# Start-up blanking of the stacked query and key buffers, redistributed between the vector and pool engines

A Trainium2 kernel in raw Bass, reviewed for correctness before it was run.

## The reference

~~~python
import numpy as np
import jax
import jax.numpy as jnp
def _softmax(x, axis=-1):
    return jax.nn.softmax(x, axis=axis)
def _gelu(x):
    return jax.nn.gelu(x, approximate=True)
def _silu(x):
    return jax.nn.silu(x)
def _sigmoid(x):
    return jax.nn.sigmoid(x)
def _layernorm(x, axis=-1, eps=1e-05):
    m = jnp.mean(x, axis=axis, keepdims=True)
    v = jnp.var(x, axis=axis, keepdims=True)
    return (x - m) / jnp.sqrt(v + eps)
def _scatter_add(tgt, idx, src, axis=0):
    return tgt.at[idx].add(src)
def _segment_sum(src, seg, n):
    return jax.ops.segment_sum(src, seg, n)
kernel_name = 'mk_seq_preln_d1_jaxref_r8_f59ed2'
def setup_inputs(seed: int=0):
    np.random.seed(seed)
    _w = jnp.asarray
    def _L0_attn_setup():
        import jax, jax.numpy as jnp
        import numpy as np
        NUM_HEADS = 16
        def _stablemax3_s(x):
            pos = 1.0 + x * (1.0 + 0.5 * x * (1.0 + x / 3.0))
            neg = 1.0 / (1.0 - x * (1.0 - 0.5 * x * (1.0 - x / 3.0)))
            return jnp.where(x >= 0, pos, neg)
        def stablemax3(logits, axis=-1):
            logits = logits - jnp.max(logits, axis=axis, keepdims=True)
            s = _stablemax3_s(logits)
            return s / jnp.sum(s, axis=axis, keepdims=True)
        key = jax.random.key(seed)
        k1, k2, k3 = jax.random.split(key, 3)
        B, S, D = (2, 256, 128)
        x = jax.random.normal(k1, (B, S, D), dtype=jnp.float32)
        w_qkv = jax.random.normal(k2, (3 * D, D), dtype=jnp.float32) * 0.02
        w_out = jax.random.normal(k3, (D, D), dtype=jnp.float32) * 0.02
        b_out = jnp.zeros((D,), dtype=jnp.float32)
        return {'x': x, 'w_qkv': w_qkv, 'w_out': w_out, 'b_out': b_out}
    _L0_attn_in = _L0_attn_setup()
    def _L0_ffn_setup():
        import jax, jax.numpy as jnp
        import numpy as np
        B, S, D, F, E, K = (4, 256, 128, 512, 4, 2)
        key = jax.random.key(seed)
        k = jax.random.split(key, 6)
        x = jax.random.normal(k[0], (B, S, D), jnp.float32)
        router_w = jax.random.normal(k[1], (D, E), jnp.float32) * D ** (-0.5)
        router_b = jnp.zeros((E,), jnp.float32)
        w1 = jax.random.normal(k[2], (E, D, F), jnp.float32) * 0.02
        w3 = jax.random.normal(k[3], (E, D, F), jnp.float32) * 0.02
        w2 = jax.random.normal(k[4], (E, F, D), jnp.float32) * 0.02
        return {'x': x, 'router_w': router_w, 'router_b': router_b, 'w1': w1, 'w3': w3, 'w2': w2}
    _L0_ffn_in = _L0_ffn_setup()
    _d = {'L0_attn_x': _L0_attn_in['x'], 'L0_attn_w_qkv': _L0_attn_in['w_qkv'], 'L0_attn_w_out': _L0_attn_in['w_out'], 'L0_attn_b_out': _L0_attn_in['b_out'], 'L0_ffn_router_w': _L0_ffn_in['router_w'], 'L0_ffn_router_b': _L0_ffn_in['router_b'], 'L0_ffn_w1': _L0_ffn_in['w1'], 'L0_ffn_w3': _L0_ffn_in['w3'], 'L0_ffn_w2': _L0_ffn_in['w2']}
    _x0 = _d['L0_attn_x']
    _d['L0_attn_x'] = jax.random.normal(jax.random.fold_in(jax.random.key(seed), 1), (32, 256, 128), dtype=_x0.dtype)
    del _x0
    return _d
def reference(L0_attn_x, L0_attn_w_qkv, L0_attn_w_out, L0_attn_b_out, L0_ffn_router_w, L0_ffn_router_b, L0_ffn_w1, L0_ffn_w3, L0_ffn_w2):
    def _L0_attn_ref(x, w_qkv, w_out, b_out):
        import jax, jax.numpy as jnp
        import numpy as np
        NUM_HEADS = 16
        def _stablemax3_s(x):
            pos = 1.0 + x * (1.0 + 0.5 * x * (1.0 + x / 3.0))
            neg = 1.0 / (1.0 - x * (1.0 - 0.5 * x * (1.0 - x / 3.0)))
            return jnp.where(x >= 0, pos, neg)
        def stablemax3(logits, axis=-1):
            logits = logits - jnp.max(logits, axis=axis, keepdims=True)
            s = _stablemax3_s(logits)
            return s / jnp.sum(s, axis=axis, keepdims=True)
        B, S, D = x.shape
        H = NUM_HEADS
        hd = D // H
        scale = hd ** (-0.5)
        qkv = x @ w_qkv.T
        qkv = qkv.reshape(B, S, 3, H, hd)
        qkv = jnp.transpose(qkv, (2, 0, 3, 1, 4))
        q, k, v = (qkv[0], qkv[1], qkv[2])
        attn = jnp.einsum('bhsd,bhtd->bhst', q, k) * scale
        attn = stablemax3(attn, axis=-1)
        out = jnp.einsum('bhst,bhtd->bhsd', attn, v)
        out = jnp.transpose(out, (0, 2, 1, 3)).reshape(B, S, D)
        return out @ w_out.T + b_out
    def _L0_ffn_ref(x, router_w, router_b, w1, w3, w2):
        import jax, jax.numpy as jnp
        import numpy as np
        B, S, D, F, E, K = (4, 256, 128, 512, 4, 2)
        b, s, d = x.shape
        T = b * s
        e = router_w.shape[1]
        xf = x.reshape(T, d)
        logits = xf @ router_w + router_b
        probs = jax.nn.softmax(logits, axis=-1)
        top_p, top_i = jax.lax.top_k(probs, K)
        top_p = top_p / jnp.sum(top_p, axis=-1, keepdims=True)
        gates = jnp.zeros((T, e), xf.dtype).at[jnp.arange(T)[:, None], top_i].add(top_p)
        h = jax.nn.silu(jnp.einsum('td,edf->etf', xf, w1)) * jnp.einsum('td,edf->etf', xf, w3)
        expert_out = jnp.einsum('etf,efd->etd', h, w2)
        out = jnp.einsum('te,etd->td', gates, expert_out)
        return out.reshape(b, s, d)
    x = L0_attn_x
    x = x + _L0_attn_ref(_layernorm(x, axis=-1), L0_attn_w_qkv, L0_attn_w_out, L0_attn_b_out)
    x = x + _L0_ffn_ref(_layernorm(x, axis=-1), L0_ffn_router_w, L0_ffn_router_b, L0_ffn_w1, L0_ffn_w3, L0_ffn_w2)
    return x
_drawn_inputs = setup_inputs
def setup_inputs(seed=0):
    import zlib
    import numpy as np
    out = dict(_drawn_inputs(seed))
    spreads = {'L0_attn_b_out': (0.0, 0.1), 'L0_ffn_router_b': (0.0, 0.8)}
    factors = {'L0_attn_w_qkv': 8.0,
     'L0_attn_w_out': 8.0,
     'L0_ffn_router_w': 8.0,
     'L0_ffn_w1': 6.373,
     'L0_ffn_w3': 6.343,
     'L0_ffn_w2': 6.352}
    for name, (base, spread) in spreads.items():
        noise = np.random.default_rng([zlib.crc32(name.encode()), seed]).standard_normal(out[name].shape)
        drawn = base * np.exp(spread * noise) if base else spread * noise
        out[name] = jnp.asarray(drawn.astype(out[name].dtype))
    for name, factor in factors.items():
        out[name] = (out[name] * factor).astype(out[name].dtype)
    return out
~~~

## The kernel before

This version passed the check below.

Parts that the change does not touch are left out, as marked.

~~~python
import concourse.bass as bass
from concourse import mybir
from contextlib import ExitStack
def attention_then_experts_kernel(nc: bass.Bass, x: bass.AP, w_qkv: bass.AP, w_out: bass.AP, b_out: bass.AP,
                                  router_w: bass.AP, router_b: bass.AP, w1: bass.AP, w3: bass.AP, w2: bass.AP,
                                  out: bass.AP):
    F32 = mybir.dt.float32
    F32R = mybir.dt.float32r
    ALU = mybir.AluOpType
    ACT = mybir.ActivationFunctionType
    AX = mybir.AxisListType
    B, S, D = x.shape
    E, _, F = w1.shape
    H = 16
    HD = D // H
    SCALE = float(HD) ** -0.5
    EPS = 1e-5
    C = S // 128
    G = H // 4
    FB = F // 128
    NB = E * FB
    U = G * C
    MROW = 96
    KROWS = MROW + 2
    UP = NB // 2
    scratch = nc.dram_tensor("qk_scratch", [4, 128, S], F32).ap()
# ... lines 27 to 29 left out
    with ctx:
        def sb(name, shape, dt=F32):
            return ctx.enter_context(nc.sbuf_tensor(name, shape, dt))
        def sem(name):
            return ctx.enter_context(nc.semaphore(name))
# ... lines 35 to 96 left out
        sc = ctx.enter_context(nc.psum_tensor("sc", [128, 2, 4 * S], F32))
        up_a = ctx.enter_context(nc.psum_tensor("up_a", [128, 2 * S], F32))
        up_b = ctx.enter_context(nc.psum_tensor("up_b", [128, 2 * S], F32))
        pv = ctx.enter_context(nc.psum_tensor("pv", [128, 2, S], F32))
        misc = ctx.enter_context(nc.psum_tensor("misc", [128, 512], F32))
# ... lines 102 to 106 left out
        consts_v = sem("consts_v")
        blank = [sem(f"blank{i}") for i in range(2)]
        split_ok = sem("split_ok")
        wT_full = sem("wT_full")
        proj_ok = sem("proj_ok")
        x_loaded = sem("x_loaded")
        xr_loaded = sem("xr_loaded")
        xres_ok = sem("xres_ok")
        agg_ok = sem("agg_ok")
        var_ok = sem("var_ok")
        lnv_ok = sem("lnv_ok")
        rstd0_ok = sem("rstd0_ok")
        newton_step = sem("newton_step")
        rstd_ok = sem("rstd_ok")
        xn_ok = sem("xn_ok")
        xn2_ok = sem("xn2_ok")
        xnT_full = sem("xnT_full")
        xnT_ok = sem("xnT_ok")
        qk_full = sem("qk_full")
        qk_out = sem("qk_out")
        qk_hi_ok = sem("qk_hi_ok")
        qk_ok = sem("qk_ok")
        v_full = sem("v_full")
        v_ok = sem("v_ok")
        qk_stored = sem("qk_stored")
        stacked = [sem(f"stacked{i}") for i in range(2)]
        s_full = sem("s_full")
        s_used = sem("s_used")
        mT_full = sem("mT_full")
        m_hi_ok = sem("m_hi_ok")
        m_ok = sem("m_ok")
        m_stacked = [[sem(f"m_stacked{h}{i}") for i in range(2)] for h in range(2)]
        w_full = sem("w_full")
        sq_ok = sem("sq_ok")
        poly_ok = sem("poly_ok")
        ln_ok = sem("ln_ok")
        p_ok = sem("p_ok")
        pv_full = sem("pv_full")
        o_ok0 = sem("o_ok0")
        o_ok1 = sem("o_ok1")
        oq_full = sem("oq_full")
        den_ok = sem("den_ok")
        attn_ok = sem("attn_ok")
        attnT_full = sem("attnT_full")
        attnT_ok = sem("attnT_ok")
        res_full = sem("res_full")
        y_ok = sem("y_ok")
        xn2T_full = sem("xn2T_full")
        xn2_out = sem("xn2_out")
        xn2_hi_ok = sem("xn2_hi_ok")
        xn2_lo_ok = sem("xn2_lo_ok")
        lg_full = sem("lg_full")
        lg_ok = sem("lg_ok")
        shift_ok = sem("shift_ok")
        exp_ok = sem("exp_ok")
        top_ok = sem("top_ok")
        compared = sem("compared")
        rank_step = sem("rank_step")
        gates_ok = sem("gates_ok")
        a_full = sem("a_full")
        silu_ok = sem("silu_ok")
        b_full = sem("b_full")
        hid_ok = sem("hid_ok")
        down_full = sem("down_full")
        acc_ok = sem("acc_ok")
        stored = [sem(f"stored{i}") for i in range(2)]
        RANK = 2 + E.bit_length() - 1
        GATE = 4
        def no(i, off):
            return 2 * i + off
        def has(i, off):
            return not isinstance(i, int) or 0 <= no(i, off) < B
        def after(eng, s, count):
            if not isinstance(count, int) or count > 0:
                eng.wait_ge(s, count)
        def pair_count(i, off, each):
            return (i + off // 2 + 1) * each
        def over_batches(eng, half_a, half_b):
            for n in range(-2, 4):
                half_a(n // 2, n % 2)
                half_b(n // 2, n % 2)
            with eng.Fori(2, B // 2 - 1) as i:
                for off in range(2):
                    half_a(i, off)
                    half_b(i, off)
            for n in range(B - 2, B + 2):
                half_a(n // 2, n % 2)
                half_b(n // 2, n % 2)
        def blank_stacks(eng, par):
            eng.memset(q_stack[par][0:MROW].bitcast(F32), 0.0).then_inc(blank[par], 1)
            eng.memset(k_stack[par][0:MROW].bitcast(F32), 0.0).then_inc(blank[par], 1)
            eng.wait_ge(blank[par], 2)
            eng.memset(k_stack[par][MROW:KROWS].bitcast(F32), 1.0).then_inc(blank[par], 1)
            eng.wait_ge(blank[par], 3)
        block = ctx.enter_context(nc.Block())
        @block.sync
        def _(sp):
            sp.dma_start(poly[:, 4, 0:3 * D].rearrange("p (s d) -> p s d", s=3),
                         w_qkv.rearrange("(s o) d -> o s d", s=3)).then_inc(ld_proj, 16)
            sp.dma_start(poly[:, 4, 3 * D:4 * D], w_out).then_inc(ld_proj, 16)
            def other_weights():
                sp.dma_start(b_out_all[:], row_to_all(b_out, D)).then_inc(ld_bias, 16)
                sp.dma_start(router_b_all[:], row_to_all(router_b, E)).then_inc(ld_bias, 16)
                sp.dma_start(rw_raw[:], router_w).then_inc(ld_bias, 16)
                sp.dma_start(poly[:, 0:2, :].rearrange("p a (b f) -> p (a b) f", b=2),
                             w1.rearrange("e d f -> d e f")).then_inc(ld_experts, 16)
                sp.dma_start(poly[:, 2:4, :].rearrange("p a (b f) -> p (a b) f", b=2),
                             w3.rearrange("e d f -> d e f")).then_inc(ld_experts, 16)
                sp.dma_start(w2_sb[:], w2.rearrange("e (c p) d -> p (e c) d", p=128)).then_inc(ld_experts, 16)
            def value(v):
                if not isinstance(v, int):
                    sp.compute_val(v)
                return v
            def address(offset):
                value(offset)
                value(offset * 4)
                return offset
            def batch_at(t, offset):
                return bass.AP(t.tensor, offset, [[D, 128], [128 * D, C], [1, D]])
            def first_half(i, off):
                n = no(i, off)
                par = (off + 1) % 2
                xn_used, x_from, y_from = value(n + 2), address((n + 2) * S * D), address(n * S * D)
                split, scratch_read, w_used = value(n + 2), value(pair_count(i, off, 128)), value(U * n)
                stored_qk, res_used = value(16 * (n + 2)), value(n)
                if has(i, off + 2):
                    after(sp, xn_ok, xn_used)
                    sp.dma_start(x_in[:], batch_at(x, x_from)).then_inc(x_loaded, 16)
                if isinstance(i, int) and n == -2:
                    other_weights()
                if has(i, off + 1):
                    after(sp, qk_ok, split)
                    after(sp, stacked[1 - par], scratch_read)
                    sp.dma_start(scratch.rearrange("a p t -> p a t"),
                                 qk_split[:].rearrange("p a t -> p (a t)").rearrange(
                                     "p (a t) -> p a t", t=S).bitcast(F32)).then_inc(qk_stored, 16)
                    after(sp, w_full, w_used)
                    sp.wait_ge(qk_stored, stored_qk)
                    if isinstance(i, int) and 0 <= n + 1 < 2:
                        sp.wait_ge(blank[par], 3)
                    for stack, parts in ((q_stack, (0, 0, 2, 2)), (k_stack, (1, 3, 1, 3))):
                        for r, part in enumerate(parts):
                            sp.dma_start(stack[par][HD * r:HD * (r + 1), :, :].bitcast(F32),
                                         scratch[part].rearrange("(h d) t -> d h t", d=HD)).then_inc(stacked[par], 16)
                if has(i, off):
                    after(sp, xres_ok, res_used)
                    sp.dma_start(x_res[:], batch_at(x, y_from)).then_inc(xr_loaded, 16)
            def second_half(i, off):
                n = no(i, off)
                m_split_at, added, out_at = [value(2 * (n + 1) + h + 1) for h in range(2)], value(E * C * (n - 1)), address((n - 2) * S * D)
                if has(i, off + 1):
                    par = (off + 1) % 2
                    for h in range(2):
                        heads = slice(h * H // 2, (h + 1) * H // 2)
                        sp.wait_ge(m_ok, m_split_at[h])
                        for a in range(2):
                            sp.dma_start(q_stack[par][MROW + a:MROW + a + 1, heads, :].bitcast(F32),
                                         m_split[:, a, :].bitcast(F32)).then_inc(m_stacked[h][par], 16)
                if has(i, off - 2):
                    par = off % 2
                    sp.wait_ge(acc_ok, added)
                    sp.dma_start(batch_at(out, out_at), y_acc[par][:]).then_inc(stored[par], 16)
            over_batches(sp, first_half, second_half)
            for par in range(2):
                sp.wait_ge(stored[par], 16 * (B // 2))
        @block.gpsimd
        def _(pool):
            nc.gpsimd.memset(ident[:], 0.0).then_inc(consts_ok, 1)
            nc.gpsimd.memset(earlier[:], 1.0).then_inc(consts_ok, 1)
            nc.gpsimd.memset(eps_all[:], EPS)
            nc.gpsimd.memset(minus_half[:], -0.5)
            nc.gpsimd.memset(zero[:], 0.0)
            nc.gpsimd.memset(three_halves[:], 1.5).then_inc(consts_ok, 1)
            pool.wait_ge(consts_ok, 3)
            nc.gpsimd.affine_select(out=ident[:], in_=ident[:], compare_op=ALU.not_equal, fill=1.0, base=0,
                                    pattern=[[-1, 128]], channel_multiplier=1).then_inc(ident_ok, 1)
            nc.gpsimd.affine_select(out=earlier[:], in_=earlier[:], compare_op=ALU.is_ge, fill=0.0, base=-1,
                                    pattern=[[1, E], [-1, E]], channel_multiplier=0).then_inc(consts_ok, 1)
            pool.wait_ge(consts_ok, 4)
            def first_half(i, off):
                if has(i, off + 1):
                    m = no(i, off) + 1
                    pool.wait_ge(qk_out, m + 1)
                    after(pool, qk_stored, 16 * m)
                    nc.gpsimd.tensor_tensor(qk_split[:, 0, :], qk[:], zero[:].to_broadcast([128, 2 * S]), ALU.add).then_inc(qk_hi_ok, 1)
                    pool.wait_ge(qk_hi_ok, m + 1)
                    nc.gpsimd.tensor_tensor(qk_split[:, 1, :], qk[:], qk_split[:, 0, :].bitcast(F32),
                                            ALU.subtract).then_inc(qk_ok, 1)
                if isinstance(i, int) and no(i, off) == -1:
                    blank_stacks(pool, 1)
                if isinstance(i, int) and no(i, off) == 0:
                    pool.wait_ge(ld_bias, 16 * 3)
                if has(i, off):
                    m = no(i, off)
                    pool.wait_ge(xr_loaded, 16 * (m + 1))
                    after(pool, y_ok, C * m)
                    for c in range(C):
                        last = nc.gpsimd.tensor_tensor(x_resb[:, c, :], x_res[:, c, :], b_out_all[:], ALU.add)
                    last.then_inc(xres_ok, 1)
            def second_half(i, off):
                lo, hi = (0 if has(i, off - 1) else C), (2 * C if has(i, off + 2) else C)
                if lo < hi:
                    n = no(i, off)
                    k = n + 2
                    s = slice(lo, hi)
                    pool.wait_ge(agg_ok, k + 1)
                    nc.gpsimd.tensor_tensor(var_eps[:, s], mean_var[:, s, 1], eps_all[:, s], ALU.add).then_inc(var_ok, 1)
                    pool.wait_ge(var_ok, k + 1)
                    nc.gpsimd.tensor_tensor(half_var[:, s], var_eps[:, s], minus_half[:, s],
                                            ALU.mult).then_inc(newton_step, 1)
                    pool.wait_ge(rstd0_ok, k + 1)
                    nc.gpsimd.tensor_tensor(newton[:, s], rstd0[:, s], rstd0[:, s], ALU.mult).then_inc(newton_step, 1)
                    pool.wait_ge(newton_step, 4 * k + 2)
                    nc.gpsimd.tensor_tensor(newton[:, s], newton[:, s], half_var[:, s], ALU.mult).then_inc(newton_step, 1)
                    pool.wait_ge(newton_step, 4 * k + 3)
                    nc.gpsimd.tensor_tensor(newton[:, s], newton[:, s], three_halves[:, s],
                                            ALU.add).then_inc(newton_step, 1)
                    pool.wait_ge(newton_step, 4 * k + 4)
                    if has(i, off - 1):
                        after(pool, xn2T_full, n - 1)
                    if has(i, off + 2):
                        after(pool, xnT_full, n + 2)
                    nc.gpsimd.tensor_tensor(rstd[:, s], rstd0[:, s], newton[:, s], ALU.mult).then_inc(rstd_ok, 1)
                    nc.gpsimd.drain()
                    for t in range(lo, hi):
                        dst, src = ((xn2[:, t, :], y_acc[(off - 1) % 2][:, t, :]) if t < C
                                    else (xn[:, t - C, :], x_in[:, t - C, :]))
                        ins = nc.gpsimd.tensor_scalar(dst, src, mean_var[:, t, 0:1], rstd[:, t:t + 1], ALU.subtract,
                                                      ALU.mult)
                        if t == C - 1:
                            ins.then_inc(xn2_ok, 1)
                        if t == 2 * C - 1:
                            ins.then_inc(xn_ok, 1)
                if has(i, off - 1):
                    m = no(i, off) - 1
                    pool.wait_ge(xn2_out, m + 1)
                    after(pool, b_full, UP * m)
                    after(pool, lg_full, m)
                    nc.gpsimd.tensor_tensor(xn2_hi[:], xn2_T[:], zero[:].to_broadcast([128, S]), ALU.add).then_inc(xn2_hi_ok, 1)
                    pool.wait_ge(xn2_hi_ok, m + 1)
                    nc.gpsimd.tensor_tensor(xn2_lo[:], xn2_T[:], xn2_hi[:].bitcast(F32),
                                            ALU.subtract).then_inc(xn2_lo_ok, 1)
                    m = no(i, off) - 1
                    pool.wait_ge(compared, m + 1)
                    for c in range(C):
                        last = nc.gpsimd.tensor_tensor(equal[:, c], equal[:, c], earlier[:], ALU.mult)
                    last.then_inc(rank_step, 1)
                    pool.wait_ge(rank_step, RANK * m + 1)
                    nc.gpsimd.tensor_tensor(above[:].rearrange("p c i j -> p (c i j)"),
                                            above[:].rearrange("p c i j -> p (c i j)"),
                                            equal[:].rearrange("p c i j -> p (c i j)"),
                                            ALU.add).then_inc(rank_step, 1)
                    j, step = E // 2, 2
                    while j:
                        pool.wait_ge(rank_step, RANK * m + step)
                        dst = above[:, :, :, 0:j] if j > 1 else rank[:].unsqueeze(3)
                        nc.gpsimd.tensor_tensor(dst, above[:, :, :, 0:j], above[:, :, :, j:2 * j],
                                                ALU.add).then_inc(rank_step, 1)
                        j, step = j // 2, step + 1
            over_batches(pool, first_half, second_half)
        @block.scalar
        def _(act):
            def first_half(i, off):
                n = no(i, off)
                act.preload_act_table_set("silu_and_others")
                def square(u):
                    k = U * n + u
                    act.wait_ge(w_full, k + 1)
                    after(act, poly_ok, k - 1 if u > 1 else k - u)
                    nc.scalar.activation(w_sq[:, u % 2, :], sc[:, u % 2, :], ACT.Square).then_inc(sq_ok, 1)
                for u in range(U):
                    if 1 < u < U - 1 and has(i, off):
                        square(u)
                    if u == 2 and has(i, off + 1):
                        m, par = n + 1, (off + 1) % 2
                        act.wait_ge(v_full, m + 1)
                        act.wait_ge(consts_v, 4)
                        after(act, pv_full, G * (m - 1))
# ... lines 385 to 390 left out
                        act.wait_ge(attnT_full, m + 1)
                        after(act, res_full, m)
                        nc.scalar.copy(attn_T[:], misc[:, 0:S]).then_inc(attnT_ok, 1)
                    if has(i, off - 2):
                        k = UP * (n - 2) + u
                        act.wait_ge(a_full, k + 1)
                        after(act, hid_ok, k - 1 if u > 1 else k - u)
                        nc.scalar.activation(silu_a[:, u % 2, :], up_a[:], ACT.Silu).then_inc(silu_ok, 1)
                    if u == U - 1 and has(i, off):
                        square(u)
                    if u == 0 and has(i, off):
                        square(0)
                        square(1)
                    if u == 0 and has(i, off + 1):
                        m = n + 1
                        act.wait_ge(qk_full, m + 1)
                        after(act, qk_ok, m)
                        nc.scalar.copy(qk[:], misc[:]).then_inc(qk_out, 1)
            def second_half(i, off):
                n = no(i, off)
                act.preload_act_table_set("natural_log_exp_and_others")
                def log_of(g):
                    act.wait_ge(poly_ok, U * n + C * (g + 1))
                    nc.scalar.activation(poly[:, C * g:C * (g + 1), :], poly[:, C * g:C * (g + 1), :], ACT.Ln,
                                         bias=two[:]).then_inc(ln_ok, 1)
                def weights_of(g):
                    act.wait_ge(ln_ok, G * n + g + 1)
                    nc.scalar.activation(poly[:, C * g:C * (g + 1), :], poly[:, C * g:C * (g + 1), :], ACT.Exp,
                                         scale=-1.0).then_inc(p_ok, 1)
                if has(i, off):
                    log_of(0)
                if has(i, off):
                    log_of(1)
                lo, hi = (0 if has(i, off - 1) else C), (2 * C if has(i, off + 2) else C)
                if lo < hi:
                    k = n + 2
                    s = slice(lo, hi)
                    act.wait_ge(var_ok, k + 1)
                    nc.scalar.activation(ln_var[:, s], var_eps[:, s], ACT.Ln).then_inc(lnv_ok, 1)
                    act.wait_ge(lnv_ok, k + 1)
                    after(act, rstd_ok, k)
                    nc.scalar.activation(rstd0[:, s], ln_var[:, s], ACT.Exp, scale=-0.5).then_inc(rstd0_ok, 1)
                for g in range(G):
                    if has(i, off):
                        if 0 < g < G - 1:
                            log_of(g + 1)
                        weights_of(g)
                    if g == 1 and has(i, off - 1):
                        m = n - 1
                        act.wait_ge(xn2T_full, m + 1)
                        after(act, xn2_lo_ok, m)
                        nc.scalar.copy(xn2_T[:], misc[:, 0:S]).then_inc(xn2_out, 1)
                if has(i, off - 1):
                    m = n - 1
                    act.wait_ge(shift_ok, m + 1)
                    after(act, gates_ok, GATE * m)
                    nc.scalar.activation(exp_l[:], shifted[:], ACT.Exp).then_inc(exp_ok, 1)
            act.wait_ge(consts_v, 4)
            over_batches(act, first_half, second_half)
        @block.vector
        def _(dve):
            nc.vector.memset(two[:], 2.0).then_inc(consts_v, 1)
            for par in range(2):
                nc.vector.memset(v_pad[par][:], 0.0)
            nc.vector.memset(gates[0][:], 0.0).then_inc(consts_v, 1)
            dve.wait_ge(consts_v, 2)
            for par in range(2):
                nc.vector.memset(v_pad[par][:, :, :, HD], 1.0).then_inc(consts_v, 1)
            dve.wait_ge(wT_full, 1)
            by_part = misc[:].rearrange("p (s d) -> p s d", s=4)
            for part, factor in ((0, 1.0), (1, -SCALE), (2, 1.0), (3, 1.0)):
                nc.vector.tensor_scalar(proj_T[:, part, :], by_part[:, part, :], factor, None,
                                        ALU.mult).then_inc(proj_ok, 1)
            def split_weights(k, hi, lo, raw):
                nc.vector.tensor_copy(hi, raw).then_inc(split_ok, 1)
                dve.wait_ge(split_ok, 2 * k + 1)
                nc.vector.tensor_tensor(lo, raw, hi.bitcast(F32), ALU.subtract).then_inc(split_ok, 1)
            def split_w1():
                dve.wait_ge(ld_experts, 16 * 3)
                split_weights(0, w1_hi[:].rearrange("p e f -> p (e f)"), w1_lo[:].rearrange("p e f -> p (e f)"),
                              poly[:, 0:2, :].rearrange("p a n -> p (a n)"))
            def split_w3_and_router():
                split_weights(1, w3_hi[:].rearrange("p e f -> p (e f)"), w3_lo[:].rearrange("p e f -> p (e f)"),
                              poly[:, 2:4, :].rearrange("p a n -> p (a n)"))
                dve.wait_ge(ld_bias, 16 * 3)
                split_weights(2, rw_hi[:], rw_lo[:], rw_raw[:])
            def first_half(i, off):
                n = no(i, off)
                def hidden(u):
                    k = UP * (n - 2) + u
                    dve.wait_ge(b_full, k + 1)
                    dve.wait_ge(silu_ok, k + 1)
                    if u == 0:
                        after(dve, down_full, E * (n - 2))
                    nc.vector.tensor_tensor(hid[:, 2 * u:2 * u + 2, :].rearrange("p a t -> p (a t)"),
                                            silu_a[:, u % 2, :], up_b[:], ALU.mult).then_inc(hid_ok, 1)
                def polynomial(u):
                    k = U * n + u
                    dve.wait_ge(sq_ok, k + 1)
                    if u % C == 0:
                        after(dve, pv_full, G * (n - 1) + u // C + 1)
                    nc.vector.scalar_tensor_tensor(poly[:, u, :], w_sq[:, u % 2, :], 3.0, sc[:, u % 2, :],
                                                   ALU.add, ALU.mult).then_inc(poly_ok, 1)
                def gate_step(k):
                    m, par = n - 2, off % 2
                    if k == 0:
                        dve.wait_ge(rank_step, RANK * (m + 1))
                        dve.wait_ge(exp_ok, m + 1)
                        op = nc.vector.scalar_tensor_tensor(chosen[:], rank[:], 1.5, exp_l[:], ALU.is_lt, ALU.mult)
                    if k == 1:
                        dve.wait_ge(gates_ok, GATE * m + 1)
                        op = nc.vector.tensor_reduce(chosen_sum[:], chosen[:], AX.X, ALU.add)
                    if k == 2:
                        dve.wait_ge(gates_ok, GATE * m + 2)
                        op = nc.vector.reciprocal(chosen_r[:], chosen_sum[:])
                    if k == 3:
                        dve.wait_ge(gates_ok, GATE * m + 3)
                        op = nc.vector.tensor_tensor(gates[par][:], chosen[:],
                                                     chosen_r[:].unsqueeze(2).to_broadcast([128, C, E]), ALU.mult)
                    op.then_inc(gates_ok, 1)
                if has(i, off - 1):
                    dve.wait_ge(pv_full, G * n)
                    after(dve, oq_full, C * (n - 1))
                    nc.vector.tensor_copy(o_T[:, 2:4, :], pv[:]).then_inc(o_ok1, 1)
                if has(i, off + 1):
                    m = n + 1
                    dve.wait_ge(xnT_full, m + 1)
                    after(dve, v_full, m)
                    nc.vector.tensor_copy(xn_T[:], misc[:, 0:S]).then_inc(xnT_ok, 1)
                if isinstance(i, int) and n == -1:
                    blank_stacks(dve, 0)
                if isinstance(i, int) and n == 0:
                    split_w3_and_router()
                for u in range(U):
                    if has(i, off - 2):
                        hidden(u)
                    if has(i, off):
                        polynomial(u)
                    if u in (1, 2, 3, 4) and has(i, off - 2):
                        gate_step(u - 1)
                    if u in (2, 3) and has(i, off - 1):
                        m, c = n - 1, u - 2
                        by_head = (misc[:] if c == 0 else pv[:].rearrange("p a t -> p (a t)")).rearrange(
                            "p (h e) -> p h e", e=32)
                        dve.wait_ge(oq_full, C * m + c + 1)
                        nc.vector.reciprocal(den_r[:, c, :], by_head[:, :, HD]).then_inc(den_ok, 1)
                        dve.wait_ge(den_ok, C * m + c + 1)
                        after(dve, attnT_full, m)
                        nc.vector.tensor_tensor(attn[:, c, :].rearrange("p (h d) -> p h d", d=HD),
                                                by_head[:, :, 0:HD],
                                                den_r[:, c, :].unsqueeze(2).to_broadcast([128, H, HD]),
                                                ALU.mult).then_inc(attn_ok, 1)
                    if u == 4 and has(i, off + 2):
                        dve.wait_ge(x_loaded, 16 * (n + 3))
                        for c in range(C):
                            nc.vector.bn_stats(stats[:, C + c, :], x_in[:, c, :])
                    if u == 6 and has(i, off - 1):
                        m, par = n - 1, (off - 1) % 2
                        dve.wait_ge(res_full, m + 1)
                        dve.wait_ge(xres_ok, m + 1)
                        after(dve, stored[par], pair_count(i, off - 3, 16))
                        for c in range(C):
                            nc.vector.tensor_tensor(y_acc[par][:, c, :], misc[:, c * D:(c + 1) * D],
                                                    x_resb[:, c, :], ALU.add).then_inc(y_ok, 1)
                if isinstance(i, int) and n == -1:
                    split_w1()
            def second_half(i, off):
                n = no(i, off)
                def statistics():
                    lo, hi = (0 if has(i, off - 1) else C), (2 * C if has(i, off + 2) else C)
                    k = n + 2
                    if lo < hi:
                        if has(i, off - 1):
                            dve.wait_ge(y_ok, C * n)
                        after(dve, xn_ok, min(n + 2, B) if isinstance(i, int) else n + 2)
                        after(dve, xn2_ok, n - 1)
                        for c in range(C if has(i, off - 1) else 0):
                            nc.vector.bn_stats(stats[:, c, :], y_acc[(off - 1) % 2][:, c, :])
                        nc.vector.drain()
                        for s in range(lo, hi):
                            last = nc.vector.bn_aggr(mean_var[:, s, :], stats[:, s, :])
                        last.then_inc(agg_ok, 1)
                def scores_max(u):
                    g, c = u // C, u % C
                    dve.wait_ge(s_full, U * (n + 1) + u + 1)
                    if u == 0:
                        after(dve, mT_full, 2 * (n + 1))
                    nc.vector.tensor_reduce(mx[:, c, 4 * g:4 * g + 4],
                                            sc[:, u % 2, :].rearrange("p (j t) -> p j t", j=4), AX.X, ALU.min,
                                            negate=True).then_inc(s_used, 1)
                def add_expert(e):
                    m, par = n - 2, off % 2
                    dve.wait_ge(down_full, E * m + e + 1)
                    bank = (up_a, up_b)[e % 2]
                    for c in range(C):
                        after(dve, acc_ok, E * C * m + C * e - (C - 1) + c if e else 0)
                        nc.vector.scalar_tensor_tensor(y_acc[par][:, c, :], bank[:, c * D:(c + 1) * D],
                                                       gates[par][:, c, e:e + 1], y_acc[par][:, c, :], ALU.mult,
                                                       ALU.add).then_inc(acc_ok, 1)
                def route_logits():
                    m = n - 1
                    dve.wait_ge(lg_full, m + 1)
                    after(dve, gates_ok, GATE * m)
                    for c in range(C):
                        last = nc.vector.tensor_tensor(logits[:, c, :], misc[:, c * E:(c + 1) * E], router_b_all[:],
                                                       ALU.add)
                    last.then_inc(lg_ok, 1)
                    dve.wait_ge(lg_ok, m + 1)
                    nc.vector.tensor_reduce(top_l[:], logits[:], AX.X, ALU.max).then_inc(top_ok, 1)
                    dve.wait_ge(top_ok, m + 1)
                    after(dve, exp_ok, m)
                    nc.vector.tensor_tensor(shifted[:], logits[:], top_l[:].unsqueeze(2).to_broadcast([128, C, E]),
                                            ALU.subtract).then_inc(shift_ok, 1)
                def split_maxima(h):
                    m = n + 1
                    dve.wait_ge(mT_full, 2 * m + h + 1)
                    after(dve, m_stacked[1 - h][(off + h) % 2], pair_count(i, off + h, 32))
                    nc.vector.tensor_scalar(m_split[:, 0, :], misc[0:H // 2, 0:S], 1.0, None,
                                            ALU.add).then_inc(m_hi_ok, 1)
# ... lines 610 to 642 left out
        def _(pe):
# ... lines 644 to 769 left out
            def second_half(i, off):
                n = no(i, off)
                if isinstance(i, int) and n == 0:
                    pe.wait_ge(split_ok, 6)
                    pe.wait_ge(ld_experts, 16 * 3)
# ... lines 775 to 862 left out
_INS = ['L0_attn_x', 'L0_attn_w_qkv', 'L0_attn_w_out', 'L0_attn_b_out', 'L0_ffn_router_w', 'L0_ffn_router_b',
        'L0_ffn_w1', 'L0_ffn_w3', 'L0_ffn_w2']
_OUTS = [((32, 256, 128), 'float32')]
def kernel(**inputs):
# ... lines 867 to 872 left out
    for name in _INS:
        a = _np.ascontiguousarray(inputs[name])
        arrays[f"in_{name}_dram"] = a
        args.append(nc.dram_tensor(f"in_{name}_dram", a.shape, _mybir.dt.from_np(a.dtype), kind="ExternalInput").ap())
    for i, (shape, dtype) in enumerate(_OUTS):
        dt = _mybir.dt.from_np(_np.dtype(dtype))
        args.append(nc.dram_tensor(f"out_{i}_dram", shape, dt, kind="ExternalOutput").ap())
# ... lines 880 to 884 left out
~~~

## The change

The change splits the helper that blanks the stacked query and key buffers into three single-memset helpers, so that each memset can be placed where its engine has slack. For buffer pair 0, the pool engine writes the rows of ones during its constant set-up. The vector engine zeroes the query stack at the top of its trip n = -1 and the key stack after it has copied `xn_T`. Buffer pair 1 stays on the pool engine in its old order, and the sync engine still waits for three increments before it loads either pair.

~~~diff
--- before.py
+++ after.py
@@ -191,14 +191,14 @@
                     half_b(i, off)
             for n in range(B - 2, B + 2):
                 half_a(n // 2, n % 2)
                 half_b(n // 2, n % 2)
-        def blank_stacks(eng, par):
+        def blank_q(eng, par):
             eng.memset(q_stack[par][0:MROW].bitcast(F32), 0.0).then_inc(blank[par], 1)
+        def blank_k(eng, par):
             eng.memset(k_stack[par][0:MROW].bitcast(F32), 0.0).then_inc(blank[par], 1)
-            eng.wait_ge(blank[par], 2)
+        def blank_k_ones(eng, par):
             eng.memset(k_stack[par][MROW:KROWS].bitcast(F32), 1.0).then_inc(blank[par], 1)
-            eng.wait_ge(blank[par], 3)
         block = ctx.enter_context(nc.Block())
         @block.sync
         def _(sp):
             sp.dma_start(poly[:, 4, 0:3 * D].rearrange("p (s d) -> p s d", s=3),
@@ -282,8 +282,10 @@
                                     pattern=[[-1, 128]], channel_multiplier=1).then_inc(ident_ok, 1)
             nc.gpsimd.affine_select(out=earlier[:], in_=earlier[:], compare_op=ALU.is_ge, fill=0.0, base=-1,
                                     pattern=[[1, E], [-1, E]], channel_multiplier=0).then_inc(consts_ok, 1)
             pool.wait_ge(consts_ok, 4)
+            blank_k_ones(pool, 0)
+            pool.wait_ge(blank[0], 1)
             def first_half(i, off):
                 if has(i, off + 1):
                     m = no(i, off) + 1
                     pool.wait_ge(qk_out, m + 1)
@@ -292,9 +294,13 @@
                     pool.wait_ge(qk_hi_ok, m + 1)
                     nc.gpsimd.tensor_tensor(qk_split[:, 1, :], qk[:], qk_split[:, 0, :].bitcast(F32),
                                             ALU.subtract).then_inc(qk_ok, 1)
                 if isinstance(i, int) and no(i, off) == -1:
-                    blank_stacks(pool, 1)
+                    blank_q(pool, 1)
+                    blank_k(pool, 1)
+                    pool.wait_ge(blank[1], 2)
+                    blank_k_ones(pool, 1)
+                    pool.wait_ge(blank[1], 3)
                 if isinstance(i, int) and no(i, off) == 0:
                     pool.wait_ge(ld_bias, 16 * 3)
                 if has(i, off):
                     m = no(i, off)
@@ -475,8 +481,10 @@
                 dve.wait_ge(ld_bias, 16 * 3)
                 split_weights(2, rw_hi[:], rw_lo[:], rw_raw[:])
             def first_half(i, off):
                 n = no(i, off)
+                if isinstance(i, int) and n == -1:
+                    blank_q(dve, 0)
                 def hidden(u):
                     k = UP * (n - 2) + u
                     dve.wait_ge(b_full, k + 1)
                     dve.wait_ge(silu_ok, k + 1)
@@ -517,9 +525,9 @@
                     dve.wait_ge(xnT_full, m + 1)
                     after(dve, v_full, m)
                     nc.vector.tensor_copy(xn_T[:], misc[:, 0:S]).then_inc(xnT_ok, 1)
                 if isinstance(i, int) and n == -1:
-                    blank_stacks(dve, 0)
+                    blank_k(dve, 0)
                 if isinstance(i, int) and n == 0:
                     split_w3_and_router()
                 for u in range(U):
                     if has(i, off - 2):
~~~

## The check

The check is the build for the chip, then a run in the instruction-level simulator with its race detector on. The run must end, and the outputs must be finite and agree with the reference within bounds. The ways it can end:

A. it passes
B. a data race: two accesses to the same memory (SBUF, PSUM or DRAM) that nothing orders, a PSUM bank conflict among them
C. a semaphore race: a wait that different increments can meet, or an increment or clear that is not ordered with a wait and can change what the wait sees
D. deadlock or hang: instructions wait on each other for ever, whether the build finds the cycle, the simulator stops, or the run times out
E. NaN or inf turns up in an output or on the way
F. wrong values: finite, but they differ from the reference by more than the check allows
G. a read of memory that was never written or still holds another tile's data, or an access out of bounds
H. the build refuses the kernel: no space, an operand or instruction that the hardware rules do not allow, or a check of the builder such as low-precision accumulation
I. the chip stops the program with an error

## The review, before the run

**What moved.** `blank[0]` used to have one producer, the vector engine. It now has two: pool issues `blank_k_ones(pool, 0)` in set-up, and the vector engine issues `blank_q(dve, 0)` and `blank_k(dve, 0)` on trip n = -1. `blank[1]` keeps one producer (pool) and its waits at 2 and 3.

**Data in the stacks.**
- The three memsets of pair 0 cover disjoint regions: `q_stack[0][0:96]`, `k_stack[0][0:96]` and `k_stack[0][96:98]`. Their mutual order does not matter.
- The first later writer is the sync engine's stack DMA. For `n + 1 == 0` it runs after `sp.wait_ge(blank[par], 3)`. Exactly three increments ever reach `blank[0]`, so 3 can only mean that all three memsets are complete. That wait is sound.
- The shown writers of `q_stack[0][96:98]` are the `m_split` DMAs, which come later in sync program order.
- The PE code is elided. A PE read gated on `stacked[0]` would inherit the sync engine's wait.
- Dropping the vector engine's own waits at 2 and 3 costs nothing, because no later vector instruction shown touches the stacks.

**Deadlock.** Pool's new wait can be met by its own memset. `blank_k(dve, 0)` sits behind `dve.wait_ge(xnT_full, m + 1)`, which needs `xn` from pool, and pool reaches that without needing vector blanking. The sync engine's wait therefore ends.

**Shapes, dtypes, numerics.** These are the same memsets with the same `bitcast(F32)` views and values. Start partitions 0 and 96 are unchanged. Every byte blanked before is still blanked.

**Doubtful place: `pool.wait_ge(blank[0], 1)`.** Pool's ones memset raises the count by one, and so does the vector engine's `blank_q(dve, 0)`. The wait names its own memset only if the vector increment is ordered after the wait or after that memset's increment, so the vector path to that point matters:
- The shown prologue waits on `consts_v` (its own) and `wT_full` (PE). If the elided PE code gates the weight transposes on pool's identity matrix, that is `ident_ok`, raised by the affine_select before pool's ones memset.
- First half, n = -2: only `has(i, off + 2)` holds. The wait is `x_loaded >= 16`, and the sync engine issues that load with no wait because `xn_used` is 0.
- Second half, n = -2: `statistics()` has `after(dve, xn_ok, 0)` and `after(dve, xn2_ok, -3)`, and both are skipped. The other vector work shown there belongs to batches that do not exist yet.
- First half, n = -1: `blank_q(dve, 0)` is the first instruction, ahead of the `xnT_full` wait.

No shown wait on this path depends on anything pool does after `pool.wait_ge(blank[0], 1)`. The vector increment can therefore arrive first and satisfy the wait while pool's memset of 16 × 256 = 4096 elements per partition is still running. As the Trainium architecture overview says, engines run independently and synchronise only through semaphores.

`blank_k(dve, 0)` does not share this problem. `xnT_full` leads back through PE and `xn_ok` to pool work after its set-up wait. The old position, after the `xn_T` copy, had the same protection, and hoisting the query memset removed it.

**Consequence.** No value goes wrong, because the sync engine waits for the full 3 and pool reads nothing from the stack. It is still an intermediate-count wait that either of two unordered increments can meet. The other semaphores whose increments are shown are each raised from a single engine's stream, so the passing version is no evidence that this pattern is tolerated. A detector working on ordering would object even when pool's increment happens to land first. One increment per semaphore, or removing pool's wait, would close it.

**Least trust:** `pool.wait_ge(blank[0], 1)` against `blank_q(dve, 0)` at the top of trip n = -1.

Chances: A 19%, B 4%, C 72%, D 1%, E 1%, F 1%, G 1%, H 1%, I 0%.

Forecast: C

## The result

The version failed with a semaphore race.

~~~text
SemaphoreRace: DVE (I-1657) increments semaphore 106:blank0 from 1 to 2 and is not ordered after Pool (I-356)'s wait for it >= 1, which can be met by Pool (I-354) (incremented it to 1) and also by this update: on hardware the wait may pass after either.
~~~

## The repair

A later version passed the same check. Against the failing version:

~~~diff
--- before.py
+++ after.py
@@ -100,18 +100,19 @@
         pv = ctx.enter_context(nc.psum_tensor("pv", [128, 2, S], F32))
         misc = ctx.enter_context(nc.psum_tensor("misc", [128, 512], F32))
         ld_proj = sem("ld_proj")
         ld_bias = sem("ld_bias")
         ld_experts = sem("ld_experts")
         ident_ok = sem("ident_ok")
         consts_ok = sem("consts_ok")
         consts_v = sem("consts_v")
         blank = [sem(f"blank{i}") for i in range(2)]
+        ones_ok = [sem(f"ones_ok{i}") for i in range(2)]
         split_ok = sem("split_ok")
         wT_full = sem("wT_full")
         proj_ok = sem("proj_ok")
         x_loaded = sem("x_loaded")
         xr_loaded = sem("xr_loaded")
         xres_ok = sem("xres_ok")
         agg_ok = sem("agg_ok")
         var_ok = sem("var_ok")
         lnv_ok = sem("lnv_ok")
@@ -191,19 +192,19 @@
                     half_b(i, off)
             for n in range(B - 2, B + 2):
                 half_a(n // 2, n % 2)
                 half_b(n // 2, n % 2)
         def blank_q(eng, par):
             eng.memset(q_stack[par][0:MROW].bitcast(F32), 0.0).then_inc(blank[par], 1)
         def blank_k(eng, par):
             eng.memset(k_stack[par][0:MROW].bitcast(F32), 0.0).then_inc(blank[par], 1)
         def blank_k_ones(eng, par):
-            eng.memset(k_stack[par][MROW:KROWS].bitcast(F32), 1.0).then_inc(blank[par], 1)
+            eng.memset(k_stack[par][MROW:KROWS].bitcast(F32), 1.0).then_inc(ones_ok[par], 1)
         block = ctx.enter_context(nc.Block())
         @block.sync
         def _(sp):
             sp.dma_start(poly[:, 4, 0:3 * D].rearrange("p (s d) -> p s d", s=3),
                          w_qkv.rearrange("(s o) d -> o s d", s=3)).then_inc(ld_proj, 16)
             sp.dma_start(poly[:, 4, 3 * D:4 * D], w_out).then_inc(ld_proj, 16)
             def other_weights():
                 sp.dma_start(b_out_all[:], row_to_all(b_out, D)).then_inc(ld_bias, 16)
                 sp.dma_start(router_b_all[:], row_to_all(router_b, E)).then_inc(ld_bias, 16)
@@ -237,19 +238,20 @@
                 if has(i, off + 1):
                     after(sp, qk_ok, split)
                     after(sp, stacked[1 - par], scratch_read)
                     sp.dma_start(scratch.rearrange("a p t -> p a t"),
                                  qk_split[:].rearrange("p a t -> p (a t)").rearrange(
                                      "p (a t) -> p a t", t=S).bitcast(F32)).then_inc(qk_stored, 16)
                     after(sp, w_full, w_used)
                     sp.wait_ge(qk_stored, stored_qk)
                     if isinstance(i, int) and 0 <= n + 1 < 2:
-                        sp.wait_ge(blank[par], 3)
+                        sp.wait_ge(blank[par], 2)
+                        sp.wait_ge(ones_ok[par], 1)
                     for stack, parts in ((q_stack, (0, 0, 2, 2)), (k_stack, (1, 3, 1, 3))):
                         for r, part in enumerate(parts):
                             sp.dma_start(stack[par][HD * r:HD * (r + 1), :, :].bitcast(F32),
                                          scratch[part].rearrange("(h d) t -> d h t", d=HD)).then_inc(stacked[par], 16)
                 if has(i, off):
                     after(sp, xres_ok, res_used)
                     sp.dma_start(x_res[:], batch_at(x, y_from)).then_inc(xr_loaded, 16)
             def second_half(i, off):
                 n = no(i, off)
@@ -278,34 +280,34 @@
             nc.gpsimd.memset(zero[:], 0.0)
             nc.gpsimd.memset(three_halves[:], 1.5).then_inc(consts_ok, 1)
             pool.wait_ge(consts_ok, 3)
             nc.gpsimd.affine_select(out=ident[:], in_=ident[:], compare_op=ALU.not_equal, fill=1.0, base=0,
                                     pattern=[[-1, 128]], channel_multiplier=1).then_inc(ident_ok, 1)
             nc.gpsimd.affine_select(out=earlier[:], in_=earlier[:], compare_op=ALU.is_ge, fill=0.0, base=-1,
                                     pattern=[[1, E], [-1, E]], channel_multiplier=0).then_inc(consts_ok, 1)
             pool.wait_ge(consts_ok, 4)
             blank_k_ones(pool, 0)
-            pool.wait_ge(blank[0], 1)
+            pool.wait_ge(ones_ok[0], 1)
             def first_half(i, off):
                 if has(i, off + 1):
                     m = no(i, off) + 1
                     pool.wait_ge(qk_out, m + 1)
                     after(pool, qk_stored, 16 * m)
                     nc.gpsimd.tensor_tensor(qk_split[:, 0, :], qk[:], zero[:].to_broadcast([128, 2 * S]), ALU.add).then_inc(qk_hi_ok, 1)
                     pool.wait_ge(qk_hi_ok, m + 1)
                     nc.gpsimd.tensor_tensor(qk_split[:, 1, :], qk[:], qk_split[:, 0, :].bitcast(F32),
                                             ALU.subtract).then_inc(qk_ok, 1)
                 if isinstance(i, int) and no(i, off) == -1:
                     blank_q(pool, 1)
                     blank_k(pool, 1)
                     pool.wait_ge(blank[1], 2)
                     blank_k_ones(pool, 1)
-                    pool.wait_ge(blank[1], 3)
+                    pool.wait_ge(ones_ok[1], 1)
                 if isinstance(i, int) and no(i, off) == 0:
                     pool.wait_ge(ld_bias, 16 * 3)
                 if has(i, off):
                     m = no(i, off)
                     pool.wait_ge(xr_loaded, 16 * (m + 1))
                     after(pool, y_ok, C * m)
                     for c in range(C):
                         last = nc.gpsimd.tensor_tensor(x_resb[:, c, :], x_res[:, c, :], b_out_all[:], ALU.add)
                     last.then_inc(xres_ok, 1)
~~~

## Which parts matter

Each of these was run through the same check:

- only the part of the repair at lines 109 to 109 (from `split_ok = sem("split_ok")`) of the failing version: failed with a semaphore race, as before
- the repair without its part at lines 200 to 200 (from `eng.memset(k_stack[par][MROW:KROWS].bitcast(F32), 1.0).then_inc(blank[`) of the failing version: deadlocked ("DeadlockException: Deadlock detected! / simulate(): machine quiescent with 51 timeline(s) still parked — deadlock: /   core 0 I-1661: parked on SemWait { wait: SyncWait { sync_type: semaphore, id: 124, ant_name: Some("xnT_full"), wait_mode: sem_ge_imm, wait_value: Some(1), wait_reg: None }, receive_overhead_ns: 7 }")
- the repair without its part at lines 246 to 246 (from `sp.wait_ge(blank[par], 3)`) of the failing version: deadlocked ("DeadlockException: Deadlock detected! / simulate(): machine quiescent with 47 timeline(s) still parked — deadlock: /   core 0 I-1669: parked on SemWait { wait: SyncWait { sync_type: semaphore, id: 135, ant_name: Some("s_full"), wait_mode: sem_ge_imm, wait_value: Some(1), wait_reg: None }, receive_overhead_ns: 7 }")
- the repair without its part at lines 287 to 287 (from `pool.wait_ge(blank[0], 1)`) of the failing version: failed with a data race ("RaceCondition: Serialization hazard (Pool instruction with Q7 core 0 writing SBUF partitions 96-111 then Pool instruction with Q7 core 6 writing SBUF partitions 96-111): the earlier instruction is Pool instruction #14 and engine Pool is only synchronized with Pool instructions through #13 when the current instruction issues; two Q7 cores both reading, or both writing, the same 16 SBUF partitions at the same time can corrupt data and hang the Pool engine (seen on trn2 hardware). Make the Pool engine wait for the earlier instruction's completion before it ")
- the repair without its part at lines 302 to 302 (from `pool.wait_ge(blank[1], 3)`) of the failing version: deadlocked ("DeadlockException: Deadlock detected! / simulate(): machine quiescent with 6 timeline(s) still parked — deadlock: /   core 0 I-1700: parked on SemWait { wait: SyncWait { sync_type: semaphore, id: 124, ant_name: Some("xnT_full"), wait_mode: sem_ge_imm, wait_value: Some(2), wait_reg: None }, receive_overhead_ns: 11 }")

## Why

**The fault.** Two engines raise `blank[0]`, and nothing orders them around one wait.

- In pool's set-up, `blank_k_ones(pool, 0)` raises it, and the next line is `pool.wait_ge(blank[0], 1)`. That wait is meant to report pool's own memset.
- At the top of the vector engine's first half for n = -1, `blank_q(dve, 0)` raises the same semaphore. It is the vector engine's first increment of it.

In the tool's run pool came first: "incremented it to 1" by Pool (I-354). The vector update then took the count "from 1 to 2". `blank_k(dve, 0)` comes later in the same in-order stream and would be 2 to 3, so the update named must be `blank_q(dve, 0)`.

Nothing makes that update wait for pool to pass the wait. With the opposite arrival the count reaches 1 from the vector engine alone, and the wait passes while pool's memset may still run. The tool objects to the missing order, not to the order that occurred.

**A run confirms the missing order.** With the repair less line 200, nothing raises `ones_ok`. Pool's `pool.wait_ge(ones_ok[0], 1)` stands in its set-up, ahead of the second half that raises `xn_ok`, so pool is held there. The vector engine's `dve.wait_ge(xnT_full, m + 1)` for m = 0 stands after `blank_q(dve, 0)`. The tool shows an instruction parked on `xnT_full` for value 1, which fits this wait: the vector engine went past `blank_q` while pool never left set-up.

The same run shows that `xnT_full` lies behind pool's wait, so `blank_k(dve, 0)`, placed after it, was ordered.

**The repair.** The ones memset now raises `ones_ok[par]` (line 200) and pool waits on `ones_ok[0]` (line 287). Each wait then has one possible source: pool for `ones_ok[0]`, the vector engine for `blank[0]`. This is a cure, because the wait can now only mean that pool's memset has finished.

The other lines keep the counts whole:
- Line 109 only declares the semaphores. Alone it leaves the race as before.
- Line 246: `blank[par]` now reaches 2. Left at 3, the sync engine stops before the stack loads, and the tool shows a wait for `s_full` at 1.
- Line 302: `blank[1]` was never at fault, since pool alone raises it. The shared helper moved its third increment, so the old wait for 3 holds pool in its first half for n = -1, before the second half that makes the next `xn`. The tool shows a wait for `xnT_full` at 2.

**What pool's wait is for.** With line 287 left out, pool waits on `blank[0]`, which only the vector engine now raises. The check reports two Pool instructions writing partitions 96-111 from Q7 cores 0 and 6. The fitting earlier instruction is the ones memset, which starts at partition 96. The wait keeps it apart from later Pool writes, so it has to name pool's own completion.

**Not settled.** A smaller repair, moving `blank_q(dve, 0)` back behind the `xnT_full` wait, fits the evidence but was not run. No run shows how often the vector increment would land first.

## On a chip

It could do harm. If the vector increment came first, pool could go on while its ones memset was still running, and the tool text of the run without line 287 says that two Q7 cores writing the same 16 partitions "can corrupt data and hang the Pool engine (seen on trn2 hardware)". The Trainium skill's page "GPSIMD Engine Reference" likewise says that consecutive Pool instructions are no barrier between cores; whether the timing on a chip would ever let the vector engine win is not shown.

## The review in hindsight

The forecast was right. The deciding step was to walk the vector engine's prologue, both halves of n = -2 and the top of n = -1, and find "No shown wait on this path depends on anything pool does after `pool.wait_ge(blank[0], 1)`". It also correctly set `blank_k(dve, 0)` apart as ordered through `xnT_full`, and said that the tool would object even if pool's increment landed first, as it did.

Two statements fell short. In "One increment per semaphore, or removing pool's wait, would close it", the second remedy treats the wait as spare. The run without line 287, where the wait no longer covers pool's memset, fails with a data race between Q7 cores; deleting the wait itself was not run, but it would leave that memset uncovered too.

"No value goes wrong, because the sync engine waits for the full 3 and pool reads nothing from the stack" looked only at the stack's bytes. It did not ask why a wait followed directly on pool's own memset. The code held a hint: that memset covers only partitions 96 and 97, while Pool work after it, such as the split into `qk_split`, is written for 128 partitions. That core 0 served partitions 96-111 in one of the instructions, and the rule that two cores must not both write the same 16 partitions, appear only in the later tool text.

## What to carry to other kernels

When increments of one semaphore are spread over a second engine, recheck every wait below the full count: each increment that could meet it must be its intended source or be ordered after that source. A wait for all the increments that ever reach the semaphore does not depend on which lands first; an intermediate one may. Before dropping a wait on an engine's own instruction, find out what it protects, because Pool instructions can need it against one another even on different buffers. When a shared helper's increment moves to a new semaphore, recount every wait on the old one, or the run can deadlock.
